# A change to a kernel

A Trainium2 kernel in raw Bass. Each change is traced through the code before it is run; then its result is given, and at the end why.

## The inputs

From the reference program:

~~~python
kernel_name = 'mk_decoder_postln_d1_seqx_r8_88a288'
~~~

The reference program's inputs, by name, type and shape:

~~~text
x: float32 [32, 64, 128]
ctx_1024: float32 [32, 64, 128]
mask_BxS2_fk1: float32 [32, 64]
L0_attn_W_aiv: float32 [128, 3072]
L0_attn_decay_bias: float32 [1024]
L0_attn_W_mix: float32 [1024, 128]
L0_attn_b_mix: float32 [128]
L0_xattn_Wp: float32 [128, 128]
L0_xattn_bp: float32 [128]
L0_ffn_routing_W: float32 [8, 128]
L0_ffn_expert_bias: float32 [8]
L0_ffn_sW1: float32 [128, 64]
L0_ffn_sb1: float32 [64]
L0_ffn_sW2: float32 [64, 128]
L0_ffn_sb2: float32 [128]
L0_ffn_rW1: float32 [8, 128, 64]
L0_ffn_rb1: float32 [8, 64]
L0_ffn_rW2: float32 [8, 64, 128]
L0_ffn_rb2: float32 [8, 128]
~~~

## The kernel

This version passes the check below. Parts that the changes do not touch are left out, as marked.

~~~python
import concourse.bass as bass
from concourse import mybir
from contextlib import ExitStack
def decoder_layer(nc, x, ctx_in, mask, w_aiv, decay_bias, w_mix, b_mix, wp, bp, routing_w,
                  expert_bias, s_w1, s_b1, s_w2, s_b2, r_w1, r_b1, r_w2, r_b2, out):
    F32, BF16, U32 = mybir.dt.float32, mybir.dt.bfloat16, mybir.dt.uint32
    ALU, ACT, AXX = mybir.AluOpType, mybir.ActivationFunctionType, mybir.AxisListType.X
    B, S, D = x.shape
    P = 128
    SEQ_T = P // S
    TILES = B * S // P
    TG = 4
    GROUPS = TILES // TG
# ... lines 14 to 20 left out
    DK = D // NH
    HH = NH // 2
    PAIRS = HH // 2
    UNITS = 2 * TG
    VC = DK + 1
    E, HID = r_b1.shape
    MT = E * HID // P
# ... lines 28 to 32 left out
    with ExitStack() as stack:
        def sb(name, shape, dt=F32):
            return stack.enter_context(nc.sbuf_tensor(name, shape, dt))
# ... lines 36 to 70 left out
        iota_i = sb("iota_i", [P, TG * E], mybir.dt.int32)
        iota_f = sb("iota_f", [P, TG, E])
# ... lines 73 to 79 left out
        r1 = [sb(f"r1{n}", [P, TG, D]) for n in range(2)]
# ... lines 81 to 86 left out
        wp_nat, rw_nat = prob[0][:, 0:D], prob[1][0:E, 0:D]
# ... lines 88 to 93 left out
        r2 = sb("r2", [P, TG, D])
        x2 = r2
        x2T = attnT
        lg = sb("lg", [P, TG, E])
# ... lines 98 to 100 left out
        rt = [sb(f"rt{n}", [P, TG, E]) for n in range(12)]
        cf = sb("cf", [P, TG, E])
        cf_rest = sb("cf_rest", [P, TG, E])
        cf_part = sb("cf_part", [P, TG, ROWS], BF16)
        cfT = sb("cfT", [ROWS, TOK], BF16)
        hs = sb("hs", [P, MT + 1, TOK])
        hw = ctx_nat[:, :, :].rearrange("p (m t) d -> p m (t d)", m=MT)
        r3 = sb("r3", [P, TG, D])
        st = {n: sb(f"st{n}", [P, TG, 6]) for n in (1, 2, 3)}
        mv = {n: sb(f"mv{n}", [P, TG, 2]) for n in (1, 2, 3)}
        ve = {n: sb(f"ve{n}", [P, TG]) for n in (1, 2, 3)}
        less = {n: sb(f"less{n}", [P, TG]) for n in (1, 2, 3)}
# ... lines 113 to 118 stand in the diff
        ctx_in_s = [sem(f"ctx_in{g}") for g in range(GROUPS)]
        key_in = sem("key_in")
        waiv_in = [sem(f"waiv_in{n}") for n in range(4)]
# ... lines 122 to 136 left out
        res_made = {n: sem(f"res_made{n}") for n in (1, 2, 3)}
# ... lines 138 to 140 left out
        rstd_made = {n: sem(f"rstd_made{n}") for n in (1, 2, 3)}
        xn_made = {n: sem(f"xn_made{n}") for n in (1, 2, 3)}
        tr_filled, tr_copied = sem("tr_filled"), sem("tr_copied")
        kexp_made, v2_made = [sem(f"kexp_made{n}") for n in range(2)], sem("v2_made")
        score_ready, max_made, shifted = sem("score_ready"), sem("max_made"), sem("shifted")
# ... lines 146 to 151 left out
        sp_made, act_made, cf_made = sem("sp_made"), sem("act_made"), sem("cf_made")
        cb_ready, hid_ready, silu_made, hw_made = sem("cb_ready"), sem("hid_ready"), sem("silu_made"), sem("hw_made")
        y_ready = sem("y_ready")
        PREP = ["x0", "vec", "mask", "wp", "rw", "bias"] + [f"x{g}" for g in range(1, GROUPS)] + \
               [f"c{g}" for g in range(GROUPS)]
        prep_at = lambda name: PREP.index(name) + 1
        prep_bank = lambda n: (SC0, SC1, TR, PV)[n % 4]
        PREP_BIAS, PREP_ALL = prep_at("bias"), len(PREP)
# ... lines 160 to 162 left out
        ROUTE, PICK, SPLIT, ROOT = 5, 6, 4, 3
        KEY_PARTS = 16 * 2 * HH
        def tr_order():
            names = []
            for k in range(GROUPS + 2):
# ... lines 168 to 178 stand in the diff
                if 0 <= b < GROUPS:
                    names += [("prob", b * UNITS + u) for u in range(4, 8)]
            return {name: n for n, name in enumerate(names)}
        TR_AT = tr_order()
        seqs = lambda buf, n: buf[:, n, :].rearrange("p (s k) -> p s k", k=PAD)[:, :, 1:PAD]
        flat = lambda ap: ap.rearrange("p t d -> p (t d)")
# ... lines 185 to 191 stand in the diff
        block = stack.enter_context(nc.Block())
        @block.sync
        def _(sp):
# ... lines 195 to 201 left out
            for g in range(1, GROUPS):
# ... lines 203 to 213 left out
            for g in range(GROUPS):
# ... lines 215 to 220 left out
            sp.dma_start(w1_sb[:, 0:E * HID].rearrange("d (e h) -> d e h", e=E),
                         r_w1.rearrange("e d h -> d e h")).then_inc(w_in, 16)
            sp.dma_start(w1_sb[:, E * HID:], s_w1).then_inc(w_in, 16)
            sp.dma_start(w2_sb[:, 0:MT, :], r_w2.rearrange("(m e) h d -> (e h) m d", e=2)).then_inc(w_in, 16)
            sp.dma_start(w2_sb[0:HID, MT, :], s_w2).then_inc(w_in, 16)
            nine = PART * PART
            sp.dma_start(b2_rows[0:E * nine, :], r_b2[:, None, :].to_broadcast([E, nine, D])).then_inc(w_in, 16)
            sp.dma_start(b2_rows[E * nine:, :], s_b2.rearrange("(a d) -> a d", a=1).to_broadcast([nine, D])).then_inc(w_in, 16)
# ... lines 229 to 240 left out
            def store(g):
                sp.wait_ge(xn_made[3], (g + 1) * TG)
                sp.dma_start(out_t[:, g * TG:(g + 1) * TG, :], r3[:, :, :]).then_inc(out_done, 16)
# ... lines 244 to 251 left out
            sp.wait_ge(out_done, 16 * GROUPS)
        @block.gpsimd
        def _(pool):
            steps = [0]
            def step(ins):
                steps[0] += 1
                ins.then_inc(pool_step, 1)
                pool.wait_ge(pool_step, steps[0])
            step(nc.gpsimd.memset(ident[:, :], 0.0))
# ... lines 261 to 266 stand in the diff
                                               in_=sel[:, :, :].rearrange("e m (b h) -> e m b h", b=2),
                                               compare_op=ALU.not_equal, fill=1.0, base=-PART * i,
                                               pattern=[[-2 * PART * PART, MT], [-PART * PART, 2], [0, HID]],
                                               channel_multiplier=1)
                if i < PART - 1:
                    step(last)
            last.then_inc(const_made, 1)
            step(nc.gpsimd.memset(part_one[:, :, :], 0.0))
# ... lines 275 to 277 left out
            step(nc.gpsimd.memset(ind[:, :], 0.0))
# ... lines 279 to 282 left out
            nc.gpsimd.iota(iota_i[:, :], pattern=[[0, TG], [1, E]], base=0, channel_multiplier=0).then_inc(const_made, 1)
# ... lines 284 to 288 left out
            def inverse_root(n, g):
                pool.wait_ge(mv_made[n], (g + 1) * TG)
                pool.nop(nofuse=True)
                nc.gpsimd.tensor_scalar(ve[n][:, :], mv[n][:, :, 1], EPS, 1.0, ALU.add, ALU.mult).then_inc(root_step[n], 1)
                nc.gpsimd.tensor_scalar(less[n][:, :], mv[n][:, :, 0], -1.0, 1.0, ALU.mult, ALU.mult).then_inc(root_step[n], 1)
                if g:
                    pool.wait_ge(xn_made[n], g * TG)
                pool.wait_ge(root_step[n], g * ROOT + 1)
# ... lines 297 to 309 stand in the diff
                    src = ctx_key[rows, seq, :].rearrange("k b (n h d) -> k b n h d", h=2, d=DK)[:, :, :, half, :]
                    nc.gpsimd.tensor_tensor(v2[g % 2][rows, :, :, half * VC:half * VC + DK], src,
                                            mask_key[rows, seq][:, :, None, None].to_broadcast([S, SEQ_G, HH, DK]),
                                            ALU.mult).then_inc(v2_made, 1)
                    pool.wait_ge(v2_made, 2 * g + half + 1)
            def spaces():
                for n in range(2):
                    nc.gpsimd.memset(kexp[n][:, :, :, :], 0.0).then_inc(kexp_cleared, 1)
                for n in range(2):
                    step(nc.gpsimd.memset(v2[n][:, :, :, :], 0.0))
                    step(nc.gpsimd.memset(v2[n][0:S, :, :, DK:VC], 1.0))
                    step(nc.gpsimd.memset(v2[n][S:P, :, :, VC + DK:2 * VC], 1.0))
            def even(k):
                gA, gB, gC = stages(k)
                if gA is not None:
                    clamp(gA, 0)
                    clamp(gA, 1)
# ... lines 327 to 335 stand in the diff
                    values2(gA)
            def odd(k):
                gA, gB, gC = stages(k)
# ... lines 339 to 344 stand in the diff
                    for g in range(GROUPS):
                        pool.wait_ge(prep_copied, PREP_BIAS)
                        pool.wait_ge(prep_copied, prep_at(f"x{g}"))
                        xg = x_nat[:, g * TG:(g + 1) * TG, :]
                        nc.gpsimd.tensor_tensor(xg, xg, bias_bc[:, None, 0:D].to_broadcast([P, TG, D]),
                                                ALU.add).then_inc(xb_made, 1)
# ... lines 351 to 357 stand in the diff
        @block.tensor
        def _(pe):
            def prep(n):
# ... lines 361 to 369 left out
                elif name == "mask":
                    last = nc.tensor.transpose(to[:, 0:B], mask_rows[:, :, :].rearrange("b c s -> b (c s)"), ident[0:B, 0:B])
                elif name == "wp":
                    last = nc.tensor.transpose(to[:, 0:D], wp_nat[:, :], ident[:, :])
                elif name == "rw":
                    last = nc.tensor.transpose(to[:, 0:E], rw_nat[:, :], ident[0:E, 0:E])
                elif name == "bias":
                    pe.wait_ge(dve_const, 6)
                    last = nc.tensor.matmul(to[:, 0:D + E], ones_row[:, :], row_bias[:, :], start=True, stop=True)
# ... lines 379 to 385 left out
            def project_gates(g, ct):
                n = g * CT + ct
                if g == 0:
                    pe.wait_ge(waiv_in[ct // 2], 16)
                elif ct == 0:
                    pe.wait_ge(prep_copied, prep_at(f"x{g}"))
                if n:
                    pe.wait_ge(a_made, n)
                nc.tensor.matmul(ZA[:, :], waiv_sb[:, 0, ct * P:(ct + 1) * P], xT[:, g * TOK:(g + 1) * TOK],
                                 start=True, stop=True).then_inc(za_ready, 1)
                if n:
                    pe.wait_ge(i_made, n)
                nc.tensor.matmul(ZI[:, :], waiv_sb[:, 1, ct * P:(ct + 1) * P], xT[:, g * TOK:(g + 1) * TOK],
                                 start=True, stop=True).then_inc(zi_ready, 1)
            def project_value(g, ct):
                n = g * CT + ct
                if n:
                    pe.wait_ge(iv_made, n)
                nc.tensor.matmul(ZV[:, :], waiv_sb[:, 2, ct * P:(ct + 1) * P], xT[:, g * TOK:(g + 1) * TOK],
                                 start=True, stop=True).then_inc(zv_ready, 1)
            def mix(g, ct):
                if ct == 0:
                    if g == 0:
                        pe.wait_ge(wmix_in, 16)
                    else:
                        pe.wait_ge(res_made[1], g)
                    if g >= 2:
                        pe.wait_ge(res_made[3], g - 1)
                pe.wait_ge(h_made, g * CT + ct + 1)
                nc.tensor.matmul(MX[:, :], wmix_sb[:, ct, :], seqs(h_buf, ct), start=(ct == 0),
                                 stop=(ct == CT - 1)).then_inc(mix_done, 1)
            def turn_mix(g):
                pe.wait_ge(mixT_made, g + 1)
                for t in range(TG):
                    last = nc.tensor.transpose(tile(MX, t), tile(mixT, t), ident[:, :])
                last.then_inc(mix_turned, 1)
            def scores(g, t):
                T = g * TG + t
                if t == 0:
# ... lines 425 to 430 stand in the diff
                    pe.wait_ge(kexp_made[T // KT % 2], (T // (2 * KT) + 1) * KEY_PARTS)
                if T:
                    pe.wait_ge(shifted, 2 * T)
# ... lines 434 to 446 left out
            def turn_probs(g, u):
                U = g * UNITS + u
                pe.wait_ge(exp_made, U + 1)
                pe.wait_ge(tr_copied, TR_AT["prob", U])
                for p in range(PAIRS):
                    last = nc.tensor.transpose(tile(TR, p), tile(prob[u % PB], p), ident[:, :])
                last.then_inc(tr_filled, 1)
            def values(g, u):
                t, half = divmod(u, 2)
                U, T = g * UNITS + u, g * TG + t
                pe.wait_ge(tr_copied, TR_AT["prob", U] + 1)
                if half == 0:
                    pe.wait_ge(v2_made, 2 * (g + 1))
                    if T:
                        pe.wait_ge(attn_made, T)
                    if t == 0 and g:
                        pe.wait_ge(lg_made, g)
                for p in range(PAIRS):
                    pair = half * PAIRS + p
                    for b in range(SEQ_T):
                        last = nc.tensor.matmul(PV[b * S:(b + 1) * S, pair * 2 * VC:(pair + 1) * 2 * VC],
                                                probT[u % 2][:, p * P + b * S:p * P + (b + 1) * S],
                                                v2[g % 2][:, t * SEQ_T + b, pair, :], start=True, stop=True)
                last.then_inc(pv_ready, 1)
# ... lines 471 to 476 left out
            def out_proj(g):
                pe.wait_ge(shifted, (g + 1) * UNITS)
                nc.tensor.matmul(SC0[:, :], three[:, :], bp_bf[:, None, :].to_broadcast([ROWS, TG, D]),
                                 start=True, stop=False, skip_group_check=True)
                pe.wait_ge(tr_copied, TR_AT["attn", g] + 1)
                for t in range(TG):
                    last = nc.tensor.matmul(tile(SC0, t), tile(attnT, t), wpT[:, :], start=False, stop=True,
                                            skip_group_check=True)
                last.then_inc(wp_ready, 1)
            def turn_x1(g):
                if g:
                    pe.wait_ge(tr_copied, TR_AT["x1", g])
                for t in range(TG):
                    pe.wait_ge(xn_made[1], g * TG + t + 1)
                    last = nc.tensor.transpose(tile(TR, t), r1[g % 2][:, t, :], ident[:, :])
                last.then_inc(tr_filled, 1)
            def turn_x2(g):
                pe.wait_ge(tr_copied, TR_AT["x2", g])
                for t in range(TG):
                    pe.wait_ge(xn_made[2], g * TG + t + 1)
                    last = nc.tensor.transpose(tile(TR, t), x2[:, t, :], ident[:, :])
                last.then_inc(tr_filled, 1)
            def logits(g):
                pe.wait_ge(tr_copied, TR_AT["x2", g] + 1)
                pe.wait_ge(attn_made, (g + 1) * TG)
                for t in range(TG):
                    last = nc.tensor.matmul(PV[:, t * E:(t + 1) * E], tile(x2T, t), rwT[:, :], start=True, stop=True)
                last.then_inc(lg_ready, 1)
            def hidden(g, m):
# ... lines 506 to 520 stand in the diff
            def turn_cf(g):
                pe.wait_ge(cf_made, g + 1)
# ... lines 523 to 525 left out
                                            start=True, stop=True)
                last.then_inc(tr_filled, 1)
# ... lines 528 to 536 stand in the diff
            def experts_out(g, part):
                if part == 0:
                    pe.wait_ge(tr_copied, TR_AT["cf", g] + 1)
                    pe.wait_ge(silu_made, (g + 1) * (MT + 1))
                if part >= 2:
                    pe.wait_ge(hw_made, g * MT + part - 1)
                for t in range(TG):
                    if part == 0:
                        lhsT, rhs = tile(cfT, t), b2_bf[:, :]
                    elif part == 1:
                        lhsT, rhs = tile(hs[0:HID, MT, :], t), w2_sb[0:HID, MT, :]
                    else:
                        lhsT, rhs = tile(hw[:, part - 2, :], t), w2_sb[:, part - 2, :]
                    last = nc.tensor.matmul(tile(MX, t), lhsT, rhs, start=(part == 0 and t == 0),
                                            stop=(part == MT + 1), skip_group_check=True)
                if part == MT + 1:
                    last.then_inc(y_ready, 1)
            def even(k):
                gA, gB, gC = stages(k)
                A, Bs, C = gA is not None, gB is not None, gC is not None
                if k == 0:
                    project_gates(0, 0)
                    project_value(0, 0)
# ... lines 560 to 567 left out
                    pe.wait_ge(b2_step, 2 * PART - 1 + PART)
                if A:
# ... lines 570 to 575 stand in the diff
                if C:
                    out_proj(gC)
                if Bs:
# ... lines 579 to 641 stand in the diff
                    spread_cf(gC, 3)
                if A:
                    project_value(gA, 7)
                if C:
                    for part in range(MT + 2):
                        experts_out(gC, part)
                if k == 0:
                    for n in range(prep_at("x1"), len(PREP)):
# ... lines 650 to 658 stand in the diff
                if Bs:
                    values(gB, 4)
                    values(gB, 5)
                if k + 1 < GROUPS:
                    project_gates(k + 1, 0)
                if Bs:
                    turn_probs(gB, 6)
                    turn_probs(gB, 7)
                if A:
# ... lines 668 to 676 stand in the diff
            for n in range(EARLY):
                prep(n)
            pe.wait_ge(prep_copied, EARLY)
            for k in range(GROUPS + 2):
# ... lines 681 to 683 left out
        def _(act):
# ... lines 685 to 687 left out
            act.dma_start(vec_rows[R_B1:R_B1 + MT, :], r_b1.rearrange("(m e) h -> m (e h)", e=2)).then_inc(vec_in, 16)
            act.dma_start(vec_rows[R_B1 + MT:R_B1 + MT + 1, 0:HID], row(s_b1)).then_inc(vec_in, 16)
            act.dma_start(vec_rows[R_MASK:NV, :], mask.rearrange("(t b) s -> t (b s)", b=SEQ_T)).then_inc(vec_in, 16)
            def prep_copy(n):
                name, src = PREP[n], prep_bank(n)
                dst = {"vec": vec[:, :], "mask": mask_key[:, :], "wp": wpT[:, :], "rw": rwT[:, :], "bias": bias_bc[:, :]}.get(name)
                if dst is None:
# ... lines 695 to 697 left out
                nc.scalar.activation(dst, src[:, 0:dst.shape[1]], ACT.Copy,
                                     scale=float(DK) ** -0.5 if name[0] == "c" else 1.0).then_inc(prep_copied, 1)
            def gates(g, ct):
                n = g * CT + ct
                act.wait_ge(za_ready, n + 1)
                if g:
                    act.wait_ge(h_made, n - CT + 1)
                nc.scalar.activation(seqs(a_buf, ct), toks(ZA[:, :]), ACT.Sigmoid, bias=vec[:, ct:ct + 1]).then_inc(a_made, 1)
                act.wait_ge(zi_ready, n + 1)
                if n >= RING:
                    act.wait_ge(sig_made, n - RING + 1)
                nc.scalar.activation(iv_buf[:, n % RING, :], ZI[:, :], ACT.Sigmoid).then_inc(i_made, 1)
            def gate_square(g, ct):
                n = g * CT + ct
                act.wait_ge(a_clamped, n + 1)
                if n >= RING:
                    act.wait_ge(h_made, n - RING + 1)
                elif n == 0:
                    act.wait_ge(dve_const, DVE_CONSTS)
                nc.scalar.activation(seqs(q_buf, n % RING), seqs(a_buf, ct), ACT.Square).then_inc(a2_made, 1)
            def gate_sqrt(g, ct):
                n = g * CT + ct
                act.wait_ge(a2_made, n + 1)
                nc.scalar.activation(seqs(q_buf, n % RING), seqs(q_buf, n % RING), ACT.Sqrt, bias=1.0,
                                     scale=-1.0).then_inc(s_made, 1)
            def exps(g, u):
                U = g * UNITS + u
                act.wait_ge(shifted, U + 1)
                nc.scalar.activation(prob[u % PB][:, :], prob[u % PB][:, :], ACT.Exp).then_inc(exp_made, 1)
            def probs_turned(g, u):
                U = g * UNITS + u
                act.wait_ge(tr_filled, TR_AT["prob", U] + 1)
                if U >= 2:
                    act.wait_ge(pv_ready, U - 1)
                nc.scalar.activation(probT[u % 2][:, :], TR[:, :], ACT.Copy).then_inc(tr_copied, 1)
            def mix_copied(g):
                act.wait_ge(mix_done, (g + 1) * CT)
                if g:
                    act.wait_ge(score_ready, g * TG)
                nc.scalar.activation(mixT[:, :], MX[:, :], ACT.Copy).then_inc(mixT_made, 1)
# ... lines 738 to 741 left out
            def attn_copied(g):
                act.wait_ge(tr_filled, TR_AT["attn", g] + 1)
                if g:
                    act.wait_ge(hid_ready, g * (MT + 1))
                nc.scalar.activation(attnT[:, :], TR[:, :], ACT.Copy).then_inc(tr_copied, 1)
            def x2_copied(g):
                act.wait_ge(tr_filled, TR_AT["x2", g] + 1)
                act.wait_ge(wp_ready, g + 1)
                nc.scalar.activation(x2T[:, :], TR[:, :], ACT.Copy).then_inc(tr_copied, 1)
            def combine_copied(g):
                act.wait_ge(tr_filled, TR_AT["cf", g] + 1)
# ... lines 753 to 772 stand in the diff
                if m == 0 and g:
                    act.wait_ge(y_ready, g)
                nc.scalar.activation(hs[0:width, m, :], hid_bank(m)[0:width, :], ACT.Silu,
                                     bias=vec[0:width, R_B1 + m:R_B1 + m + 1]).then_inc(silu_made, 1)
            def even(k):
                gA, gB, gC = stages(k)
                A, Bs, C = gA is not None, gB is not None, gC is not None
                if k == 0:
# ... lines 781 to 809 stand in the diff
                    exps(gB, 0)
                    exps(gB, 1)
                if C:
                    route_exp(gC)
# ... lines 814 to 841 stand in the diff
                    gate_square(gA, 6)
                    gate_square(gA, 7)
# ... lines 844 to 846 left out
                if A:
                    for ct in range(4, 8):
                        gate_sqrt(gA, ct)
                if Bs:
                    nc.scalar.preload_act_table_set("natural_log_exp_and_others")
                    exps(gB, 4)
                    exps(gB, 5)
                    probs_turned(gB, 4)
# ... lines 855 to 865 stand in the diff
                prep_copy(n)
            act.wait_ge(prep_copied, EARLY)
            for k in range(GROUPS + 2):
                even(k)
                odd(k)
        @block.vector
        def _(dve):
# ... lines 873 to 880 left out
            nc.vector.memset(cf_part[:, :, E * PART * PART:E * PART * PART + PART], 1.0).then_inc(dve_const, 1)
# ... lines 882 to 892 left out
            def split(rows, to, name, done):
                def step(ins):
                    steps[name] += 1
                    ins.then_inc(done, 1)
                    dve.wait_ge(done, steps[name])
                for n in range(PART):
                    step(nc.vector.tensor_copy(b2_part[n][:, :], rows[:, :]))
                    if n < PART - 1:
                        step(nc.vector.tensor_tensor(rows[:, :], rows[:, :], b2_part[n][:, :], ALU.subtract))
                step(nc.vector.tensor_scalar(to[:, :], b2_part[0][:, :], part_of[:, 0:1], None, ALU.mult))
                for n in range(1, PART):
                    step(nc.vector.scalar_tensor_tensor(to[:, :], b2_part[n][:, :], part_of[:, n:n + 1], to[:, :],
                                                        ALU.mult, ALU.add))
            def stage_b_constants():
                dve.wait_ge(small_in, 16 * SMALL)
                nc.vector.tensor_scalar(key_bias[0:SEQ_T, :, :], mask_pair[:, :, :], 0.0, NEG, ALU.is_equal, ALU.mult).then_inc(kb_made, 1)
                dve.wait_ge(const_made, 4)
                nc.vector.tensor_copy(flat(iota_f[:, :, :]), iota_i[:, :]).then_inc(kb_made, 1)
                nc.vector.tensor_reduce(part_of[:, :], part_one[:, :, :], AXX, ALU.add).then_inc(kb_made, 1)
# ... lines 912 to 918 left out
            def front(g, ct):
                n = g * CT + ct
                dve.wait_ge(i_made, n + 1)
                dve.wait_ge(zv_ready, n + 1)
                nc.vector.tensor_tensor(iv_buf[:, n % RING, :], ZV[:, :], iv_buf[:, n % RING, :], ALU.mult).then_inc(iv_made, 1)
                dve.wait_ge(a_clamped, n + 1)
                if g:
                    dve.wait_ge(mix_done, n - CT + 1)
                nc.vector.tensor_tensor_scan(h_buf[:, ct, :], a_buf[:, ct, :], restart[:, :], 0.0,
                                             ALU.mult, ALU.add).then_inc(g_made, 1)
            def back(g, ct):
                n = g * CT + ct
                qn = n % RING
                dve.wait_ge(s_made, n + 1)
                dve.wait_ge(iv_made, n + 1)
                nc.vector.scalar_tensor_tensor(seqs(q_buf, qn), seqs(q_buf, qn), CLAMP, toks(iv_buf[:, qn, :]),
                                               ALU.max, ALU.mult).then_inc(sig_made, 1)
                dve.wait_ge(sig_made, n + 1)
                dve.wait_ge(g_made, n + 1)
                nc.vector.scalar_tensor_tensor(q_buf[:, qn, :], h_buf[:, ct, :], 1.0, q_buf[:, qn, :],
                                               ALU.min, ALU.mult).then_inc(u_made, 1)
                dve.wait_ge(u_made, n + 1)
                nc.vector.tensor_tensor_scan(h_buf[:, ct, :], a_buf[:, ct, :], q_buf[:, qn, :], 0.0,
                                             ALU.mult, ALU.add).then_inc(h_made, 1)
            def shift(g, u):
# ... lines 944 to 951 left out
                nc.vector.tensor_tensor(s3(prob[u % PB][:, :]), s3(scored[:, :]),
                                        smax[:, u % 2, :].unsqueeze(2).to_broadcast([P, HH, S]),
                                        ALU.subtract).then_inc(shifted, 1)
            def attend(g, t):
                T = g * TG + t
                pv = PV[:, 0:NH * VC].rearrange("p (h c) -> p h c", c=VC)
                dve.wait_ge(pv_ready, 2 * T + 2)
                nc.vector.reciprocal(rden[:, t % 2, :], pv[:, :, DK]).then_inc(rden_made, 1)
                dve.wait_ge(rden_made, T + 1)
                if t == 0 and g:
                    dve.wait_ge(tr_filled, TR_AT["attn", g - 1] + 1)
                nc.vector.scalar_tensor_tensor(attn[:, t, :].rearrange("p (h c) -> p h c", c=DK), pv[:, :, 0:DK],
                                               vec[:, R_MASK + T:R_MASK + T + 1],
                                               rden[:, t % 2, :].unsqueeze(2).to_broadcast([P, NH, DK]),
                                               ALU.mult, ALU.mult).then_inc(attn_made, 1)
            def stats(n, g, r):
                dve.wait_ge(res_made[n], g + 1)
                for t in range(TG):
                    nc.vector.bn_stats(st[n][:, t, :], r[:, t, :]).then_inc(st_made[n], 1)
                if g:
                    dve.wait_ge(rstd_made[n], g)
# ... lines 973 to 976 left out
            def residual1(g):
# ... lines 978 to 982 left out
                nc.vector.tensor_tensor(flat(r[:, :, :]), MX[:, :], flat(x_nat[:, g * TG:(g + 1) * TG, :]),
                                        ALU.add).then_inc(res_made[1], 1)
                stats(1, g, r)
            def residual2(g):
                dve.wait_ge(wp_ready, g + 1)
                dve.wait_ge(xn_made[1], (g + 1) * TG)
                if g:
                    dve.wait_ge(res_made[3], g)
                    dve.wait_ge(tr_filled, TR_AT["x2", g - 1] + 1)
# ... lines 992 to 995 left out
                last.then_inc(res_made[2], 1)
                stats(2, g, r2)
            def residual3(g):
# ... lines 999 to 1001 left out
                nc.vector.tensor_tensor(flat(r3[:, :, :]), MX[:, :], flat(x2[:, :, :]), ALU.add).then_inc(res_made[3], 1)
                stats(3, g, r3)
            def route_logits(g):
                dve.wait_ge(lg_ready, g + 1)
                nc.vector.tensor_tensor(lg[:, :, :], PV[:, 0:TG * E].rearrange("p (t e) -> p t e", e=E),
                                        bias_bc[:, None, D:].to_broadcast([P, TG, E]), ALU.add).then_inc(lg_made, 1)
                dve.wait_ge(lg_made, g + 1)
                nc.vector.scalar_tensor_tensor(rt[0][:, :, :], lg[:, :, :], -1.0, lg[:, :, :], ALU.mult, ALU.min).then_inc(nabs_made, 1)
                for t in range(TG):
                    nc.vector.max(top[:, t, :], lg[:, t, :]).then_inc(top_made, 1)
                for t in range(TG):
                    dve.wait_ge(top_made, g * TG + t + 1)
                    dve.nop(nofuse=True)
                    nc.vector.max_index(top_i[:, t, :], top[:, t, :], lg[:, t, :]).then_inc(topi_made, 1)
                dve.wait_ge(topi_made, g * TG + TG)
                nc.vector.tensor_copy(top_f[:, :, :], top_i[:, :, :]).then_inc(topf_made, 1)
            e, u, dlt, dg, rc = rt[1], rt[2], rt[4], rt[5], rt[6]
            def route_log(g):
                step = lambda n: dve.wait_ge(route_step, g * ROUTE + n)
                dve.wait_ge(expl_made, g + 1)
                nc.vector.tensor_scalar(u[:, :, :], e[:, :, :], 1.0, None, ALU.add).then_inc(route_step, 1)
                step(1)
                nc.vector.tensor_scalar(dlt[:, :, :], u[:, :, :], 1.0, None, ALU.subtract).then_inc(route_step, 1)
                nc.vector.tensor_scalar(rt[11][:, :, :], u[:, :, :], 1.0, None, ALU.is_equal).then_inc(route_step, 1)
# ... lines 1026 to 1030 left out
                pick = lambda n: top_f[:, :, n:n + 1].to_broadcast([P, TG, E])
                nc.vector.tensor_tensor(rt[10][:, :, :], iota_f[:, :, :], pick(0), ALU.is_equal).then_inc(pick_step, 1)
                nc.vector.tensor_tensor(rt[7][:, :, :], iota_f[:, :, :], pick(1), ALU.is_equal).then_inc(pick_step, 1)
                dve.wait_ge(pick_step, g * PICK + 2)
                nc.vector.tensor_tensor(rt[10][:, :, :], rt[10][:, :, :], rt[7][:, :, :], ALU.add).then_inc(pick_step, 1)
            def route_softplus(g):
                dve.wait_ge(ln1p_made, g + 1)
                dve.wait_ge(route_step, g * ROUTE + 5)
                nc.vector.tensor_tensor(rt[3][:, :, :], rt[3][:, :, :], rc[:, :, :], ALU.mult).then_inc(pick_step, 1)
                dve.wait_ge(pick_step, g * PICK + 4)
                nc.vector.tensor_tensor(rt[3][:, :, :], rt[3][:, :, :], rt[11][:, :, :], ALU.add).then_inc(pick_step, 1)
                dve.wait_ge(pick_step, g * PICK + 5)
                nc.vector.tensor_tensor(rt[3][:, :, :], rt[3][:, :, :], e[:, :, :], ALU.mult).then_inc(pick_step, 1)
                dve.wait_ge(pick_step, g * PICK + 6)
                nc.vector.scalar_tensor_tensor(rt[8][:, :, :], lg[:, :, :], 0.0, rt[3][:, :, :], ALU.max, ALU.add).then_inc(sp_made, 1)
            def route_combine(g):
                dve.wait_ge(act_made, g + 1)
                split = lambda n: dve.wait_ge(split_step, g * SPLIT + n)
                part = cf_part[:, :, 0:E * PART * PART].rearrange("p t (e i j) -> p t e i j", i=PART, j=PART)
                over_j = lambda ap: ap.unsqueeze(3).to_broadcast([P, TG, E, PART])
                nc.vector.tensor_tensor(cf[:, :, :], rt[9][:, :, :], rt[10][:, :, :], ALU.mult).then_inc(split_step, 1)
# ... lines 1052 to 1062 left out
            def weigh(g, m):
                dve.wait_ge(cb_ready, g * MT + m + 1)
                dve.wait_ge(silu_made, g * (MT + 1) + m + 1)
                if m == 0 and g:
                    dve.wait_ge(y_ready, g)
                nc.vector.tensor_tensor(hw[:, m, :], spread_bank(m)[:, :], hs[:, m, :], ALU.mult).then_inc(hw_made, 1)
            def even(k):
                gA, gB, gC = stages(k)
# ... lines 1071 to 1147 stand in the diff
_INS = ['x', 'ctx_1024', 'mask_BxS2_fk1', 'L0_attn_W_aiv', 'L0_attn_decay_bias', 'L0_attn_W_mix',
        'L0_attn_b_mix', 'L0_xattn_Wp', 'L0_xattn_bp', 'L0_ffn_routing_W', 'L0_ffn_expert_bias',
# ... lines 1150 to 1152 left out
def kernel(**inputs):
# ... lines 1154 to 1159 left out
    for name in _INS:
        a = _np.ascontiguousarray(inputs[name])
        arrays[f"in_{name}_dram"] = a
        args.append(nc.dram_tensor(f"in_{name}_dram", a.shape, _mybir.dt.from_np(a.dtype), kind="ExternalInput").ap())
    for i, (shape, dtype) in enumerate(_OUTS):
        dt = _mybir.dt.from_np(_np.dtype(dtype))
        args.append(nc.dram_tensor(f"out_{i}_dram", shape, dt, kind="ExternalOutput").ap())
# ... lines 1167 to 1169 left out
~~~

## The check

Each version is built for the chip and then run in the instruction-level simulator with its race detector on. The run must end, and the outputs must be finite and agree with the reference within bounds. A version can fail by a data race, a semaphore race, a deadlock, NaN or inf, wrong values, a read of memory that it has not written, or a refusal by the build. The simulator fills memory that was never written with NaN and refuses most reads of bytes that still belong to an earlier tile.

## Change 1, to the kernel above

~~~diff
--- before.py
+++ after.py
@@ -113,6 +113,7 @@
         rstd = {n: sb(f"rstd{n}", [P, TG]) for n in (1, 2, 3)}
         drop = {n: sb(f"drop{n}", [P, TG]) for n in (1, 2, 3)}
         minus_half = sb("minus_half", [P, TG])
+        half_root = sb("half_root", [P, TG, E])
         bank = [stack.enter_context(nc.psum_tensor(f"bank{n}", [P, 512], F32)) for n in range(8)]
         ZA, ZI, ZV, SC0, SC1, TR, PV, MX = bank
         x_in = [sem(f"x_in{g}") for g in range(GROUPS)]
@@ -168,11 +169,9 @@
                 b, c = k - 1, k - 2
                 if 0 <= c:
                     names.append(("attn", c))
+                    names.append(("x2", c))
                 if 0 <= b < GROUPS:
                     names.append(("x1", b))
-                if 0 <= c:
-                    names.append(("x2", c))
-                if 0 <= b < GROUPS:
                     names += [("prob", b * UNITS + u) for u in range(4)]
                 if 0 <= c:
                     names.append(("cf", c))
@@ -185,7 +184,7 @@
         toks = lambda ap: ap.rearrange("p (s k) -> p s k", k=S)
         tile = lambda ap, t: ap[:, t * P:(t + 1) * P]
         score_bank = lambda u: (SC0, SC1)[u % 2]
-        hid_bank = lambda m: (MX, SC0, SC1)[m % 3]
+        hid_bank = lambda m: (SC0, SC1, MX, SC0, SC1)[m]
         spread_bank = lambda m: (SC0, SC1)[m % 2]
         def stages(k):
             return (k if k < GROUPS else None, k - 1 if 1 <= k <= GROUPS else None, k - 2 if k >= 2 else None)
@@ -261,6 +260,7 @@
             nc.gpsimd.affine_select(out=ident[:, :], in_=ident[:, :], compare_op=ALU.not_equal, fill=1.0, base=0,
                                     pattern=[[-1, P]], channel_multiplier=1).then_inc(ident_made, 1)
             step(nc.gpsimd.memset(minus_half[:, :], -0.5))
+            step(nc.gpsimd.memset(half_root[:, :, :], 0.5))
             step(nc.gpsimd.memset(sel[:, :, :], 0.0))
             for i in range(PART):
                 last = nc.gpsimd.affine_select(out=sel[:, :, :].rearrange("e m (b h) -> e m b h", b=2),
@@ -297,13 +297,22 @@
                 nc.gpsimd.tensor_tensor(rstd[n][:, :], ve[n][:, :], minus_half[:, :], ALU.pow).then_inc(root_step[n], 1)
                 pool.wait_ge(root_step[n], g * ROOT + 3)
                 nc.gpsimd.tensor_tensor(drop[n][:, :], less[n][:, :], rstd[n][:, :], ALU.mult).then_inc(rstd_made[n], 1)
+            def normalise(n, g, r):
+                inverse_root(n, g)
+                pool.wait_ge(rstd_made[n], g + 1)
+                for t in range(TG):
+                    nc.gpsimd.tensor_scalar(r[:, t, :], r[:, t, :], rstd[n][:, t:t + 1], drop[n][:, t:t + 1],
+                                            ALU.mult, ALU.add).then_inc(xn_made[n], 1)
+            def route_root(g):
+                pool.wait_ge(sp_made, g + 1)
+                nc.gpsimd.tensor_tensor(rt[9][:, :, :], rt[8][:, :, :], half_root[:, :, :], ALU.pow).then_inc(act_made, 1)
             def values2(g):
                 if g >= 2:
                     pool.wait_ge(pv_ready, (g - 1) * UNITS)
                 if g == 0:
                     pool.wait_ge(xb_made, GROUPS)
                 else:
-                    pool.wait_ge(rstd_made[1], g)
+                    pool.wait_ge(xn_made[1], g * TG)
                 for half in range(2):
                     rows = slice(half * S, (half + 1) * S)
                     seq = slice(g * SEQ_G, (g + 1) * SEQ_G)
@@ -327,9 +336,9 @@
                     clamp(gA, 2)
                     clamp(gA, 3)
                 if gC is not None:
-                    inverse_root(2, gC)
+                    normalise(2, gC, r2)
                 if gB is not None:
-                    inverse_root(1, gB)
+                    normalise(1, gB, r1[gB % 2])
                 if k == 0:
                     spaces()
                 elif gA is not None:
@@ -339,6 +348,9 @@
                 if gA is not None:
                     clamp(gA, 4)
                     clamp(gA, 5)
+                if gC is not None:
+                    route_root(gC)
+                if gA is not None:
                     clamp(gA, 6)
                     clamp(gA, 7)
                 if k == 0:
@@ -351,7 +363,7 @@
                     pool.wait_ge(key_in, 32)
                     values2(0)
                 if gC is not None:
-                    inverse_root(3, gC)
+                    normalise(3, gC, r3)
             for k in range(GROUPS + 2):
                 even(k)
                 odd(k)
@@ -425,6 +437,7 @@
                     pe.wait_ge(tr_copied, TR_AT["x1", g] + 1)
                     if g:
                         pe.wait_ge(res_made[2], g)
+                        pe.wait_ge(silu_made, g * (MT + 1))
                 if t == 2 and g:
                     pe.wait_ge(hw_made, g * MT)
                 if t % KT == 0:
@@ -506,15 +519,11 @@
                 width = P if m < MT else HID
                 if m == 0:
                     pe.wait_ge(tr_copied, TR_AT["x2", g] + 1)
+                    pe.wait_ge(res_made[2], g + 1)
+                elif m == 2:
                     if g + 1 < GROUPS:
                         pe.wait_ge(res_made[1], g + 2)
-                    if g:
-                        pe.wait_ge(res_made[3], g)
-                elif m <= 2:
-                    pe.wait_ge(res_made[2], g + 1)
-                    if g + 1 < GROUPS:
-                        pe.wait_ge(shifted, (g + 1) * UNITS + 4)
-                else:
+                elif m >= 3:
                     pe.wait_ge(silu_made, g * (MT + 1) + m - 2)
                 nc.tensor.matmul(hid_bank(m)[0:width, :], w1_sb[:, m * P:m * P + width], x2T[:, :],
                                  start=True, stop=True).then_inc(hid_ready, 1)
@@ -528,9 +537,10 @@
             def spread_cf(g, m):
                 if m == 0:
                     pe.wait_ge(tr_copied, TR_AT["cf", g] + 1)
-                if m < 2:
-                    pe.wait_ge(silu_made, g * (MT + 1) + (5, 3)[m])
-                else:
+                    pe.wait_ge(silu_made, (g + 1) * (MT + 1))
+                    if g + 1 < GROUPS:
+                        pe.wait_ge(shifted, (g + 1) * UNITS + 4)
+                if m >= 2:
                     pe.wait_ge(hw_made, g * MT + m - 1)
                 nc.tensor.matmul(spread_bank(m)[:, :], sel[:, m, :], cfT[:, :],
                                  start=True, stop=True).then_inc(cb_ready, 1)
@@ -570,6 +580,8 @@
                     project_gates(gA, 1)
                     project_value(gA, 1)
                 if C:
+                    values(gC, 6)
+                    values(gC, 7)
                     turn_attn(gC)
                 if A:
                     project_gates(gA, 2)
@@ -579,63 +591,60 @@
                     mix(gB, 6)
                     mix(gB, 7)
                 if A:
+                    project_value(gA, 2)
                     project_gates(gA, 3)
                 if Bs:
                     turn_mix(gB)
                 if A:
-                    project_value(gA, 2)
-                if Bs:
-                    turn_x1(gB)
-                if A:
                     project_value(gA, 3)
-                if Bs:
-                    scores(gB, 0)
                 if C:
                     turn_x2(gC)
                     logits(gC)
+                    hidden(gC, 0)
+                    hidden(gC, 1)
+                if Bs:
+                    turn_x1(gB)
+                if C:
+                    hidden(gC, 2)
+                    hidden(gC, 3)
+                    hidden(gC, 4)
                 if k == 0:
                     for n in range(EARLY, prep_at("x1")):
                         prep(n)
                 if Bs:
+                    scores(gB, 0)
+                if A:
+                    project_gates(gA, 4)
+                if Bs:
+                    scores(gB, 1)
                     turn_probs(gB, 0)
                     turn_probs(gB, 1)
-                if C:
-                    hidden(gC, 0)
-                if Bs:
-                    scores(gB, 1)
                     values(gB, 0)
                     values(gB, 1)
                 if A:
-                    project_gates(gA, 4)
+                    project_value(gA, 4)
                 if Bs:
                     turn_probs(gB, 2)
                     turn_probs(gB, 3)
-                if C:
-                    hidden(gC, 1)
-                    hidden(gC, 2)
-                if A:
-                    project_value(gA, 4)
-                if Bs:
-                    values(gB, 2)
-                    values(gB, 3)
-                if C:
-                    hidden(gC, 3)
-                    hidden(gC, 4)
             def odd(k):
                 gA, gB, gC = stages(k)
                 A, Bs, C = gA is not None, gB is not None, gC is not None
                 if A:
                     project_gates(gA, 5)
+                if Bs:
+                    values(gB, 2)
+                    values(gB, 3)
+                if A:
                     project_value(gA, 5)
+                    project_gates(gA, 6)
                 if C:
                     turn_cf(gC)
                 if A:
-                    project_gates(gA, 6)
+                    project_value(gA, 6)
                 if C:
                     spread_cf(gC, 0)
                     spread_cf(gC, 1)
                 if A:
-                    project_value(gA, 6)
                     project_gates(gA, 7)
                 if C:
                     spread_cf(gC, 2)
@@ -650,9 +659,9 @@
                         prep(n)
                 if Bs:
                     scores(gB, 2)
+                    scores(gB, 3)
                     turn_probs(gB, 4)
                     turn_probs(gB, 5)
-                    scores(gB, 3)
                 if A:
                     for ct in range(4):
                         mix(gA, ct)
@@ -668,9 +677,6 @@
                     mix(gA, 4)
                 if k + 1 < GROUPS:
                     project_value(k + 1, 0)
-                if Bs:
-                    values(gB, 6)
-                    values(gB, 7)
                 if A:
                     mix(gA, 5)
             pe.wait_ge(ident_made, 1)
@@ -753,20 +759,12 @@
                 if g:
                     act.wait_ge(y_ready, g)
                 nc.scalar.activation(cfT[:, :], TR[0:ROWS, :], ACT.Copy).then_inc(tr_copied, 1)
-            def normalise(n, g, r, xn):
-                act.wait_ge(rstd_made[n], g + 1)
-                for t in range(TG):
-                    nc.scalar.activation(xn[:, t, :], r[:, t, :], ACT.Identity, bias=drop[n][:, t:t + 1],
-                                         scale=rstd[n][:, t:t + 1]).then_inc(xn_made[n], 1)
             def route_exp(g):
                 act.wait_ge(nabs_made, g + 1)
                 nc.scalar.activation(rt[1][:, :, :], rt[0][:, :, :], ACT.Exp).then_inc(expl_made, 1)
             def route_ln(g):
                 act.wait_ge(route_step, g * ROUTE + 1)
                 nc.scalar.activation(rt[3][:, :, :], rt[2][:, :, :], ACT.Ln).then_inc(ln1p_made, 1)
-            def route_sqrt(g):
-                act.wait_ge(sp_made, g + 1)
-                nc.scalar.activation(rt[9][:, :, :], rt[8][:, :, :], ACT.Sqrt).then_inc(act_made, 1)
             def silu(g, m):
                 width = P if m < MT else HID
                 act.wait_ge(hid_ready, g * (MT + 1) + m + 1)
@@ -781,29 +779,38 @@
                     gates(0, 0)
                 if A:
                     gates(gA, 1)
+                if C:
+                    probs_turned(gC, 6)
+                    probs_turned(gC, 7)
+                if A:
                     gate_square(gA, 0)
+                    gates(gA, 2)
                 if C:
                     attn_copied(gC)
                 if A:
-                    gates(gA, 2)
                     gate_square(gA, 1)
                     gates(gA, 3)
+                if Bs:
+                    mix_copied(gB)
+                if A:
                     gate_square(gA, 2)
                     gate_square(gA, 3)
-                if Bs:
-                    mix_copied(gB)
                 if k == 0:
                     for n in range(EARLY, prep_at("x1")):
                         prep_copy(n)
                 if A:
                     for ct in range(4):
                         gate_sqrt(gA, ct)
-                if Bs:
-                    normalise(1, gB, r1[gB % 2], r1[gB % 2])
+                if C:
+                    x2_copied(gC)
+                    silu(gC, 0)
+                    silu(gC, 1)
+                if Bs:
                     x1_copied(gB)
                 if C:
-                    normalise(2, gC, r2, x2)
-                    x2_copied(gC)
+                    silu(gC, 2)
+                    silu(gC, 3)
+                    silu(gC, 4)
                 if Bs or C:
                     nc.scalar.preload_act_table_set("natural_log_exp_and_others")
                 if Bs:
@@ -814,28 +821,24 @@
                 if Bs:
                     probs_turned(gB, 0)
                     probs_turned(gB, 1)
-                if C:
-                    route_ln(gC)
-                if Bs:
                     exps(gB, 2)
                     exps(gB, 3)
-                    probs_turned(gB, 2)
-                    probs_turned(gB, 3)
-                if C:
-                    for m in range(MT + 1):
-                        silu(gC, m)
-                    route_sqrt(gC)
+                if C:
+                    route_ln(gC)
                 if A:
                     gates(gA, 4)
             def odd(k):
                 gA, gB, gC = stages(k)
                 A, Bs, C = gA is not None, gB is not None, gC is not None
+                if Bs:
+                    probs_turned(gB, 2)
+                    probs_turned(gB, 3)
                 if A:
                     gates(gA, 5)
+                    gate_square(gA, 4)
                 if C:
                     combine_copied(gC)
                 if A:
-                    gate_square(gA, 4)
                     gates(gA, 6)
                     gate_square(gA, 5)
                     gates(gA, 7)
@@ -855,11 +858,6 @@
                     probs_turned(gB, 5)
                     exps(gB, 6)
                     exps(gB, 7)
-                if C:
-                    normalise(3, gC, r3, r3)
-                if Bs:
-                    probs_turned(gB, 6)
-                    probs_turned(gB, 7)
                 if k + 1 < GROUPS:
                     gates(k + 1, 0)
             for n in range(EARLY):
@@ -1071,77 +1069,80 @@
                 A, Bs, C = gA is not None, gB is not None, gC is not None
                 if A:
                     front(gA, 0)
+                if C:
+                    attend(gC, 2)
                 if Bs:
                     back(gB, 6)
+                if C:
+                    attend(gC, 3)
+                if Bs:
                     back(gB, 7)
                 if A:
                     front(gA, 1)
                 if C:
                     residual2(gC)
+                if A:
+                    front(gA, 2)
                 if Bs:
                     residual1(gB)
                 if A:
-                    front(gA, 2)
                     front(gA, 3)
+                    back(gA, 0)
+                if C:
+                    route_logits(gC)
+                if A:
+                    back(gA, 1)
                 if Bs:
                     shift(gB, 0)
-                if C:
-                    route_logits(gC)
-                if Bs:
                     shift(gB, 1)
-                if A:
-                    back(gA, 0)
                 if C:
                     route_log(gC)
                 if Bs:
                     shift(gB, 2)
                     shift(gB, 3)
-                if A:
-                    back(gA, 1)
                 if C:
                     route_softplus(gC)
-                if Bs:
-                    attend(gB, 0)
-                    attend(gB, 1)
-                if C:
-                    route_combine(gC)
             def odd(k):
                 gA, gB, gC = stages(k)
                 A, Bs, C = gA is not None, gB is not None, gC is not None
                 if A:
                     front(gA, 4)
+                if Bs:
+                    attend(gB, 0)
+                if A:
                     back(gA, 2)
                     front(gA, 5)
                 if C:
+                    route_combine(gC)
+                if Bs:
+                    attend(gB, 1)
+                if A:
+                    front(gA, 6)
+                    back(gA, 3)
+                if C:
                     weigh(gC, 0)
                     weigh(gC, 1)
                 if A:
-                    front(gA, 6)
+                    front(gA, 7)
                 if C:
                     weigh(gC, 2)
                     weigh(gC, 3)
-                if A:
-                    front(gA, 7)
-                    back(gA, 3)
                 if k == 0:
                     stage_b_constants()
                 if k == 1:
                     split_b2()
+                if A:
+                    back(gA, 4)
                 if C:
                     residual3(gC)
                 if Bs:
                     shift(gB, 4)
                     shift(gB, 5)
                 if A:
-                    back(gA, 4)
+                    back(gA, 5)
                 if Bs:
                     shift(gB, 6)
                     shift(gB, 7)
-                if A:
-                    back(gA, 5)
-                if Bs:
-                    attend(gB, 2)
-                    attend(gB, 3)
             for k in range(GROUPS + 2):
                 even(k)
                 odd(k)
~~~

### Trace

1. The hunks in order.
   - Allocation: adds `half_root` [P, TG, E].
   - `tr_order`: `x2` moves before `x1`.
   - `hid_bank`: becomes (SC0, SC1, MX, SC0, SC1)[m].
   - Pool prologue: memset of `half_root`.
   - Pool: new `normalise` writes `r` in place and increments `xn_made`; new `route_root` writes rt[9] and increments `act_made`. `values2` waits on `xn_made[1]`. Pool even/odd call the new functions.
   - PE `scores`, `hidden`, `spread_cf`: other waits around SC0, SC1 and MX.
   - PE even/odd: reordered. `values(.,6)` and `values(.,7)` move to the next even phase as `values(gC, ...)`.
   - ACT: `normalise` and `route_sqrt` are removed. `probs_turned(.,6)` and `(.,7)` move to the next even phase, after `gates(gA, 1)`.
   - DVE: reordered. `attend(.,2)` and `(.,3)` move to the next even phase.

2. Sizes. `hid_bank` has five entries for m in range(MT+1), so MT = 4. `hw` is `ctx_nat` viewed as "p (m t) d -> p m (t d)" with m = MT, and `weigh` writes hw[:, m, :] from a 512-column bank. With D = 128 (square 128-column transposes) this gives t = 4, so `ctx_nat` holds 16 tiles. Its allocation is left out. It is staged for all groups (c0 to c{GROUPS-1}), so TILES = 16 and GROUPS = 4 are strongly indicated. `mix` and `values2` also carry g >= 2 branches.

3. `half_root` and pow. The new tile costs 4*E*4 bytes per partition, a small growth. The memset is inside `step`, which waits on `pool_step`, and Pool itself reads the tile. `tensor_tensor(..., ALU.pow)` on Pool over SBUF is the form already used for `rstd`. rt[8] is ready through `sp_made`. These operands raise no objection.

4. Pool `normalise` for n = 1, g = 0. Are rstd and drop complete? `pool.wait_ge(rstd_made[n], g + 1)` gives 1, and the increment sits on the `drop` instruction. That instruction started after `root_step` reached 3, hence after the pow. Does bn_stats still read r while Pool overwrites it? `inverse_root` waits on `mv_made[1]` >= 4. The lines that increment it are left out, but they aggregate the stats. PE `turn_x1` waits on `xn_made[1]` per tile, so the read of r1[0] is ordered.

5. TR fill order in PE at k = 2, where gA = 2, gB = 1, gC = 0. Even issues attn 0, x2 0, x1 1, prob 8 to 11. Odd issues cf 0, then prob 12 to 15. This matches `tr_order`. The copy order on ACT is probs_turned(0,6), (0,7), attn, x2, x1, four probs, cf, prob 4 and 5 of the group, with 6 and 7 in the next even phase. The numbering agrees on both sides; whether the fills can reach that order in time is separate.

6. TR is one bank, and `turn_probs` waits for the preceding copy: `pe.wait_ge(tr_copied, TR_AT["prob", U])`. Order indices at k = 1: c = -1 contributes nothing, so x1 0 is index 0, prob 0 to 3 are 1 to 4, and prob 4 to 7 are 5 to 8. (k = 0 contributes nothing.) Thus `turn_probs(0, 7)` in PE odd(1) needs `tr_copied` >= 8, meaning that prob 6, index 7, has been copied.

7. Who makes the eighth copy? ACT odd(1) now ends with `probs_turned(gB, 5)`, `exps(gB, 6)`, `exps(gB, 7)`, `gates(k + 1, 0)`. At that point x1 and prob 0 to 5 have been copied, so `tr_copied` = 7. The eighth is `probs_turned(gC, 6)` in ACT even(2). It stands behind `if A: gates(gA, 1)` with gA = 2.

8. What does `gates(2, 1)` need? n = 2*8 + 1 = 17, and it runs `act.wait_ge(za_ready, n + 1)`, so 18. `za_ready` is incremented only in `project_gates`, once per call. PE odd(1) calls `project_gates(2, 0)` just before turn_probs 6 and 7, which gives 17. The eighteenth comes from `project_gates(gA, 1)` in PE even(2), after `turn_probs(gB, 7)`, `mix(gA, 4)`, `project_value(2, 0)` and `mix(gA, 5)` of odd(1).

9. Could PE get past its wait? PE's instruction stream is one program order. The Trainium skill's TensorE page limits reordering to LDWEIGHTS pulled ahead of in-flight matmuls, with MATMULs staying in program order. That cannot take a later matmul past a semaphore wait. ScalarE is strict FIFO, so its copy cannot pass `gates(2, 1)` either.
   - PE waits at `tr_copied` >= 8 for ACT.
   - ACT waits at `za_ready` >= 18 for PE.
   
   The cycle closes.

10. Do left-out lines break it? The `turn_probs`, `probs_turned`, `gates` and `project_gates` bodies are printed whole, and the tails of both odd functions are in the diff. The left-out piece of PE even(k) lies after odd(1), so it is never reached. The left-out ACT lines in odd precede the `gate_sqrt` calls and cannot hold the copy of prob 6, because its TR fill needs `exps(gB, 6)` near the end of that phase.

11. Before the change, ACT issued `probs_turned(gB, 6)` in the same odd phase, ahead of `gates(k + 1, 0)`, so the pair could drain. In the new order, k = 0 has no Bs and is safe. k = 1 is the first trip with both Bs and a following A. With only two groups, `gates(2, 1)` would not exist and this cycle would vanish; step 2 argues against that size.

12. Remaining places, up to that point. `attend(0, 2)` moving to DVE even(2) is compatible with `values(gB, 4)`, which of the attends needs only `attn_made` >= 2. PE `values(0, 6)` in even(2) needs attend 2, which follows `front(2, 0)`. That front needs `project_value(2, 0)`, itself stuck behind turn_probs 7. `gate_square(gA, 4)` earlier on ACT waits for a clamp and an earlier h, both issued independently. The C paths (`hidden`, `spread_cf`, `route_root`) first run at k = 2. PE and ACT reach none of theirs.

13. Weighing. The cycle does not depend on timing and is met at the end of odd(1), before the new bank sharing of SC0, SC1 and MX is used. No unordered access was found in the new printed code of k = 0 and k = 1. The forecast is a hang between PE in `turn_probs(0, 7)` and ACT in `gates(2, 1)`. The residual doubt is the value of GROUPS.

Verdict before the run: it deadlocks (chance of passing: 4 in 100).

### Result

The version deadlocked.

~~~text
DeadlockException: Deadlock detected!
simulate(): machine quiescent with 26 timeline(s) still parked — deadlock:
  Core 0: ACT waits for PE, PE waits for ACT.
  Core 0: ACT is stuck at I-2210 (EventSemaphore, just before kernel.py:711): za_ready (Sem130) is 17 and must be >= 18. PE I-950 (Matmult, kernel.py:406) would add 1, but comes 8 instructions after I-937, where PE is stuck; 14 more instructions would add to it.
  Core 0: PE is stuck at I-937 (Matmult, kernel.py:465): tr_copied (Sem165) is 7 and must be >= 8. ACT I-2217 (Activation, kernel.py:738) would add 1, but comes 5 instructions af
~~~

## Trying a fix

Steps 7 to 9 found this fault: ACT holds at `za_ready` 17, needing 18, in `gates(2, 1)`, while PE holds at `tr_copied` 7, needing 8, in `turn_probs(0, 7)`. A repair must place the prob 6 and 7 copies before `gates(gA, 1)`.

~~~diff
--- before.py
+++ after.py
@@ -778,10 +778,9 @@
                 if k == 0:
                     gates(0, 0)
-                if A:
-                    gates(gA, 1)
                 if C:
                     probs_turned(gC, 6)
                     probs_turned(gC, 7)
                 if A:
+                    gates(gA, 1)
                     gate_square(gA, 0)
                     gates(gA, 2)
~~~

PE issues both transposes before `project_gates(gA, 1)`, and the copies need only `pv_ready` 5 and 6 from `values(0, 4)` and `values(0, 5)`, already issued. Both sides then advance, and attends 2 and 3 still follow in the next even phase. No slot or count changes. The risk is a second fault in the C paths, first reached at k = 2, or in left-out waits; their printed orders appear consistent. Chance of passing: 80 in 100.

The patched version passed the check.

The patched version passed, so the cycle is gone; it was not run on a chip. The patch cures the fault and gives up `gates(gA, 1)` ahead of both copies. Two words say too much. "must" is too strong: `turn_probs(0, 7)` needs `tr_copied` 8, which excludes the prob 7 copy, and the cycle could also be opened on PE, by calling `project_gates(gA, 1)` of the next phase ahead of `turn_probs(gB, 7)`. "need only `pv_ready`" omits `tr_filled`, 8 and 9. Moving the copy of prob 6 alone was not tested.

## Why change 1 failed

The deciding rule comes from the code: a wait cannot be met by an instruction queued behind another wait that depends on it. Before the change, the copy of prob 6 stood in the odd phase, ahead of `gates(k + 1, 0)`, so nothing of the next even phase stood in front of it. The Trainium skill keeps MATMULs in program order and ScalarE strictly FIFO, so a chip would hang too (not run).

The trace in hindsight. Steps 6 to 9 decided it, and they hold. One sentence of step 10 says too much: it puts the left-out piece of PE even(k) after odd(1), but even(0) and even(1) come before odd(1), and only the passes from even(2) on are never reached. Step 2 inferred GROUPS = 4 with the `ctx_nat` allocation left out. The result settles that doubt: one `project_gates` increment is named and 14 more follow, so 17 + 1 + 14 = 32, which is 4 groups of 8. Step 4 relied on left-out lines that increment `mv_made`, and step 10 argued past left-out ACT and PE lines; the message agrees with step 10 that those lines do not break the cycle. The new bank sharing of SC0, SC1 and MX at k = 2 was not traced by step 12, and the first run stopped before it; the patched version keeps it and passed the check.

To carry over. When the copy that frees a single shared bank is moved into a later phase on one engine, list every wait now ahead of it, and check that no increment which those waits need is queued, directly or through another engine, behind the refilling engine's wait for that copy.
